# A change to a kernel

A Trainium2 kernel in raw Bass. Each change is traced through the code before it is run; then its result is given, and at the end why.

## The inputs

From the reference program:

~~~python
kernel_name = 'mk_xattn_ffn_d2_seqx_r8_625b05'
~~~

The reference program's inputs, by name, type and shape:

~~~text
x: float32 [32, 64, 256]
ctx_2048: float32 [32, 64, 256]
mask_BxS2_bk0: bool [32, 64]
L0_xattn_W_q: float32 [64, 64]
L0_xattn_W_k: float32 [64, 64]
L0_xattn_W_v: float32 [64, 64]
L0_xattn_W_o: float32 [64, 64]
L0_ffn_gate_w: float32 [16, 256]
L0_ffn_w1: float32 [16, 176, 256]
L0_ffn_b1: float32 [16, 176]
L0_ffn_w2: float32 [16, 256, 176]
L0_ffn_b2: float32 [16, 256]
L0_ffn_w3: float32 [16, 176, 256]
L0_ffn_b3: float32 [16, 176]
L0_ffn_sw1: float32 [352, 256]
L0_ffn_sb1: float32 [352]
L0_ffn_sw2: float32 [256, 352]
L0_ffn_sb2: float32 [256]
L0_ffn_sw3: float32 [352, 256]
L0_ffn_sb3: float32 [352]
L1_ffn_gate_w: float32 [256, 32]
L1_ffn_wg: float32 [32, 256, 96]
L1_ffn_wu: float32 [32, 256, 96]
L1_ffn_wd: float32 [32, 96, 256]
L1_ffn_sg: float32 [256, 192]
L1_ffn_su: float32 [256, 192]
L1_ffn_sd: float32 [192, 256]
~~~

## The kernel

This version passes the check below. Parts that the changes do not touch are left out, as marked.

~~~python
import concourse.bass as bass
from concourse import mybir
from contextlib import ExitStack
F32 = mybir.dt.float32
BF16 = mybir.dt.bfloat16
U32 = mybir.dt.uint32
I32 = mybir.dt.int32
U8 = mybir.dt.uint8
ALU = mybir.AluOpType
ACT = mybir.ActivationFunctionType
AX_X = mybir.AxisListType.X
P = 128
B, S, D = 32, 64, 256
TOKENS = B * S
NT = TOKENS // P
# ... lines 16 to 19 left out
DEST = D
WEIGHT = D + 1
ROW = D + 2
LIST = TOKENS + P
RING = 8
# ... lines 25 to 27 left out
        self.n, self.experts, self.top, self.f, self.fchunk = n, experts, top, f, fchunk
        self.bias = bias
        self.shared, self.fs = shared, fs
# ... lines 31 to 41 left out
def exists(tile, count):
    return not isinstance(tile, int) or 0 <= tile < count
def wait_reuse(eng, sem, tile, lag, each=1):
    if not isinstance(tile, int) or tile - lag >= 0:
        eng.wait_ge(sem, (tile - lag + 1) * each)
def hold(eng, m):
    eng.sem_inc(m.s_held, 1)
def pipeline(eng, step, tiles, unroll, lead, lag, load=None):
# ... lines 50 to 80 left out
def program(nc, a, out):
    ctx = ExitStack()
    with ctx:
        def sb(name, shape, dt=F32):
            return ctx.enter_context(nc.sbuf_tensor(name, shape, dt))
# ... lines 86 to 91 left out
        m.w_out = sb("w_out", [96, 32 * D])
# ... lines 93 to 98 left out
        m.b2 = sb("b2", [17, D])
# ... lines 100 to 108 left out
        m.dest = [sb("dest0", [P, NT, 2], I32), sb("dest1", [P, NT, 6], I32)]
        m.zrow = [sb("zrow0", [P, ROW]), sb("zrow1", [P, ROW])]
        m.tab = sb("tab", [1, 3, P + 2 * TAB_PAD], I32)
        m.bank = [ctx.enter_context(nc.psum_tensor(f"bank{i}", [P, 512], F32)) for i in range(6)]
# ... lines 113 to 121 left out
        with nc.sbuf_tensor("bias_in", [P, 16 * 352], F32) as m.bias_in:
# ... lines 123 to 131 left out
def load_experts(eng, m, a, l, part):
    s, n = m.sem_weights[l.n], l.experts // NT
    w_in, w_out = (a["w13"], a["w2"]) if l.n == 0 else (a["wgu"], a["wd"])
# ... lines 135 to 142 left out
def setup(nc, m, a):
    ctx = ExitStack()
    with ctx:
# ... lines 146 to 150 left out
        it = ctx.enter_context(nc.sbuf_tensor("iota_tmp", [P, 6 * 32 + 1], I32))
        with nc.Block() as block:
# ... lines 153 to 177 left out
            def _(pool):
# ... lines 179 to 197 left out
                for l in LAYERS:
                    k, e = l.top, l.experts
                    g.iota(m.dest[l.n][:, :, :], pattern=[[P * k, NT], [1, k]], base=0, channel_multiplier=k)
                    numbers = it[:, 0:k * e].rearrange("p (k e) -> p k e", k=k)
# ... lines 202 to 212 left out
Q, H = 0, 1
class Norms:
    def __init__(self, nc, ctx, m, name, h_lag):
        sb = lambda n, shape: ctx.enter_context(nc.sbuf_tensor(f"{name}_{n}", [P, 2] + shape, F32))
# ... lines 217 to 223 left out
        self.s_out = [sem("normed_q"), sem("normed_h")]
# ... lines 225 to 228 left out
def norm_stats(nc, dve, m, n, u, j, side, x):
    hold(dve, m)
    nc.vector.bn_stats(n.stats[:, j % 2, side, :], x).then_inc(n.s_stats[side], 1)
# ... lines 232 to 249 left out
def norm_shift(nc, dve, m, n, u, j):
    if n.sides(u, j):
        dve.wait_ge(n.s_rstd, u * 2 + j + 2)
        nc.vector.scalar_tensor_tensor(n.shift[:, j % 2, :], n.mv[:, j % 2, :, 0], -1.0, n.rstd[:, j % 2, :],
                                       ALU.mult, ALU.mult).then_inc(n.s_shift, 1)
def norm_apply(nc, act, m, n, u, j, side, x, readers):
# ... lines 256 to 260 left out
    nc.scalar.activation(n.out[side][:, b, :], x, ACT.Identity, bias=n.shift[:, j % 2, side:side + 1],
                         scale=n.rstd[:, j % 2, side:side + 1]).then_inc(n.s_out[side], 1)
def token_rows(m, t):
    return m.x[:, bass.ds(t, 1), :].rearrange("p o n -> p (o n)")
class Router:
    def __init__(self, nc, ctx, m, l, bank):
        e, k = l.experts, l.top
        name = f"route{l.n}"
        sb = lambda n, shape, dt=F32: ctx.enter_context(nc.sbuf_tensor(f"{name}_{n}", [P, 2] + shape, dt))
        sem = lambda n: m.phase.take(f"{name}_{n}")
        self.l, self.bank = l, bank
# ... lines 272 to 277 left out
        self.lg, self.top, self.negm = sb("logits", [e]), sb("top8", [8]), sb("neg_max", [1])
        self.idx = sb("index8", [8], U32)
        self.oh = sb("onehot", [k, e])
        self.sel = sb("chosen", [e], BF16)
        self.cum = ctx.enter_context(nc.sbuf_tensor(f"{name}_chosen_before", [P, e], BF16))
        self.place, self.prod = sb("place", [e]), sb("place_of_choice", [k, e])
        self.slot = sb("slot", [k], U32)
        self.cw = sb("weights_row", [17])
        self.cwk = sb("weight_of_choice", [2, 16])
        self.ex, self.sum, self.rs = sb("exps", [e]), sb("sum", [1]), sb("rsum", [1])
        self.ew, self.wt = sb("top_exps", [k]), sb("weights", [k])
        self.pay = sb("rows", [k, ROW])
        self.s_hT_ps, self.s_hT_sb, self.s_logits, self.s_lg, self.s_top, self.s_negm = sem("hT_ps"), sem("hT_sb"), sem("logits"), sem("lg"), sem("top"), sem("negm")
        self.s_idx, self.s_oh, self.s_sel, self.s_cum, self.s_rank, self.s_place = sem("idx"), sem("oh"), sem("sel"), sem("cum"), sem("rank"), sem("place")
        self.s_prod, self.s_slot, self.s_exps, self.s_w1, self.s_w2, self.s_w3 = sem("prod"), sem("slot"), sem("exps"), sem("w1"), sem("w2"), sem("w3")
        self.s_w4, self.s_weights, self.s_cwprod, self.s_cw, self.s_rows, self.s_dest = sem("w4"), sem("weights"), sem("cwprod"), sem("cw"), sem("rows"), sem("dest")
        self.s_sent = [sem("sent_even"), sem("sent_odd")]
        self.s_cwT_ps, self.s_cwT = sem("weightsT_ps"), sem("weightsT_sb")
        self.s_counts, self.s_tab, self.s_rows_ps, self.s_tables = sem("counts"), sem("table_steps"), sem("table_rows_ps"), sem("tables")
        tb = lambda n, shape, dt=F32: ctx.enter_context(nc.sbuf_tensor(f"{name}_{n}", shape, dt))
        self.nf, self.ni, self.ti, self.tf = tb("n", [P, e]), tb("n_int", [P, e], I32), tb("tiles_int", [P, e], I32), tb("tiles", [P, e])
        self.ends, self.le, self.step, self.ls = tb("ends", [P, e]), tb("le", [P, e]), tb("step", [P, e]), tb("le_step", [P, e])
        self.onesf = tb("ones", [P, e])
        self.col = tb("col", [P, 4])
def first_small(eng, m, t):
    if isinstance(t, int) and t == 0:
        eng.wait_ge(m.sem_small, m.small_count)
def router_pe_transpose(nc, pe, m, r, h, s_h, t, b):
    pe.wait_ge(s_h, t + 1)
    wait_reuse(pe, r.s_hT_sb, t, 1)
# ... lines 308 to 314 stand in the diff
def router_act_hT(nc, act, m, r, s_gu, t, b):
    act.wait_ge(r.s_hT_ps, t + 1)
    wait_reuse(act, s_gu, t, 2)
# ... lines 318 to 329 stand in the diff
    hold(dve, m)
    v.max(r.top[:, b, :], r.lg[:, b, :]).then_inc(r.s_top, 1)
def router_dve_index(nc, dve, m, r, t, b):
    v = nc.vector
    dve.wait_ge(r.s_top, t + 1)
    hold(dve, m)
    v.max_index(r.idx[:, b, :], r.top[:, b, :], r.lg[:, b, :]).then_inc(r.s_idx, 1)
    v.tensor_scalar(r.negm[:, b, :], r.top[:, b, 0:1], -1.0, None, ALU.mult).then_inc(r.s_negm, 1)
def router_dve_onehot(nc, dve, m, r, t, b):
    l = r.l
    dve.wait_ge(r.s_idx, t + 1)
    nc.vector.tensor_tensor(r.oh[:, b, :, :], m.iota_e[l.n][:, :, :], r.idx[:, b, 0:l.top].unsqueeze(2).to_broadcast([P, l.top, l.experts]),
                            ALU.is_equal).then_inc(r.s_oh, 1)
def router_dve_chosen(nc, dve, m, r, t, b):
    dve.wait_ge(r.s_oh, t + 1)
    with nc.allow_low_precision("sums of ones"):
        nc.vector.tensor_reduce(r.sel[:, b, :], r.oh[:, b, :, :].rearrange("p k e -> p e k"), AX_X, ALU.add).then_inc(r.s_sel, 1)
def router_act_exps(nc, act, m, r, t, b):
    l = r.l
    act.wait_ge(r.s_negm, t + 1)
    wait_reuse(act, r.s_weights, t, 2)
    if l.n == 0:
        nc.scalar.activation(r.ex[:, b, :], r.lg[:, b, :], ACT.Exp, bias=r.negm[:, b, :], accum_out=r.sum[:, b, :])
        nc.scalar.activation(r.ew[:, b, :], r.top[:, b, 0:l.top], ACT.Exp, bias=r.negm[:, b, :]).then_inc(r.s_exps, 1)
    else:
        nc.scalar.activation(r.ew[:, b, :], r.top[:, b, 0:l.top], ACT.Exp, scale=-1.0).then_inc(r.s_exps, 1)
def router_pe_rank(nc, pe, m, r, t, b):
    pe.wait_ge(r.s_sel, t + 1)
# ... lines 358 to 410 stand in the diff
    pool.wait_ge(r.s_weights, t + 1)
    pool.wait_ge(r.s_slot, t + 1)
    pool.wait_ge(r.s_dest, t + 1)
    hold(pool, m)
    for k in choices:
        pool.indirect_dma_start(m.lists[r.l.n][:, :], bass.IndirectOffsetOnAxis(ap=r.slot[:, b, k:k + 1], axis=0),
# ... lines 417 to 422 stand in the diff
    act.wait_ge(r.s_cwT_ps, t + 1)
    wait_reuse(act, s_z, t, 2)
    nc.scalar.activation(r.cwT[:, b, :], r.cwT_ps, ACT.Copy).then_inc(r.s_cwT, 1)
def router_pe_tables(nc, pe, m, r):
    pe.wait_ge(r.s_cum, NT + 1)
    pe.wait_ge(r.s_place, NT)
    nc.tensor.matmul(r.count_ps, m.ones[:, :], r.cum[:, :], start=True, stop=True).then_inc(r.s_counts, 1)
# ... lines 430 to 434 left out
def router_dve_tables(nc, dve, m, r):
    v, l = nc.vector, r.l
    e = l.experts
# ... lines 438 to 463 left out
    v.scalar_tensor_tensor(m.tab[:, 1, parts], r.tf[0:1, :], float(P), m.list0[l.n][0:1, :], ALU.mult, ALU.add).then_inc(r.s_tables, 1)
# ... lines 465 to 468 left out
class Shared:
    def __init__(self, nc, ctx, m, l):
# ... lines 471 to 473 left out
        self.gates, self.ups, self.out = m.pair[:, 0, :], m.pair[:, 1, :], m.pair[:, :, 3 * P:4 * P]
        self.act = ctx.enter_context(nc.sbuf_tensor(f"{name}_tanh", [P, 2, self.chunks, P], F32))
        self.hid = ctx.enter_context(nc.sbuf_tensor(f"{name}_hidden", [P, 2, self.chunks, P], F32))
        self.s_gu, self.s_act, self.s_hid, self.s_z, self.s_x = sem("gate_up_ps"), sem("tanh_done"), sem("hidden_done"), sem("out_ps"), sem("added")
        self.s_silu = sem("silu_done")
        self.groups = self.chunks if l.bias else 1
        if l.bias:
            self.biased = ctx.enter_context(nc.sbuf_tensor(f"{name}_gates", [P, 2, self.chunks, P], F32))
    def places(self, bank):
        return bank[0:self.l.shared[0][1], 0:self.chunks * P].rearrange("p (c n) -> p c n", c=self.chunks)
def shared_pe_in(nc, pe, m, s, r, t, b):
    wait_reuse(pe, s.s_hid, t, 1, s.groups)
    wait_reuse(pe, s.s_x, t, 1)
    for c, (f0, fs) in enumerate(s.l.shared):
        for half, bank in ((0, s.gates), (1, s.ups)):
            for d in range(DC):
                last = nc.tensor.matmul(bank[0:fs, c * P:(c + 1) * P], m.sw_in[s.l.n][:, d, half * s.l.fs + f0:half * s.l.fs + f0 + fs], r.hT[:, b, d, :],
                                        start=(d == 0), stop=(d == DC - 1))
    last.then_inc(s.s_gu, 1)
def shared_act(nc, act, m, s, t, b):
    act.wait_ge(s.s_gu, t + 1)
    wait_reuse(act, s.s_hid, t, 2, s.groups)
    if s.l.bias:
        for c, (f0, fs) in enumerate(s.l.shared):
            gate = s.gates[0:fs, c * P:(c + 1) * P]
            nc.scalar.activation(s.act[0:fs, b, c, :], gate, ACT.Tanh, bias=m.sbias[0:fs, c, 2:3], scale=0.5)
            last = nc.scalar.activation(s.biased[0:fs, b, c, :], gate, ACT.Identity, bias=m.sbias[0:fs, c, 0:1])
        last.then_inc(s.s_act, 1)
# ... lines 502 to 521 stand in the diff
    pe.wait_ge(s.s_hid, (t + 1) * s.groups)
    wait_reuse(pe, s.s_x, t, 1)
    if l.bias:
        pe.wait_ge(r.s_cwT, t + 1)
    for half in range(2):
        cols = slice(half * P, half * P + P)
        if l.bias:
            nc.tensor.matmul(s.out[:, half, :], r.cwT[:, b, :], m.b2[:, cols], start=True, stop=False)
        for c, (f0, fs) in enumerate(l.shared):
            last = nc.tensor.matmul(s.out[:, half, :], s.hid[0:fs, b, c, :], m.sw_out[l.n][0:fs, c, cols],
                                    start=(c == 0 and not l.bias), stop=(c == s.chunks - 1))
    last.then_inc(s.s_z, 1)
def shared_dve_add(nc, dve, m, s, t):
    dve.wait_ge(s.s_z, t + 1)
    tokens = token_rows(m, t).rearrange("p (h n) -> p h n", h=2)
    nc.vector.tensor_tensor(tokens, s.out, tokens, ALU.add).then_inc(s.s_x, 1)
def attend_heads(nc, m, a):
    l = LAYERS[0]
    ctx = ExitStack()
    with ctx:
        def sb(name, shape, dt=F32):
            return ctx.enter_context(nc.sbuf_tensor(name, shape, dt))
# ... lines 544 to 550 left out
        sh = Shared(nc, ctx, m, l)
# ... lines 552 to 554 left out
        sm, pr, pT = sb("scores", [P, 2, 512]), sb("probs", [P, 2, 512]), sb("probsT", [P, 2, 512])
# ... lines 556 to 560 left out
        s_bias, s_halved = m.sem_weights[0], sem("weights_halved")
        s_qk, s_v = sem("qk_ps"), sem("v_ps")
        s_q_sb, s_k_sb, s_v_sb = sem("q_sb"), sem("k_sb"), sem("v_sb")
        s_sc, s_max, s_sub, s_exp = sem("scores_ps"), sem("row_max"), sem("scores_less_max"), sem("probs_done")
        s_pT, s_pT_sb, s_o, s_rec, s_on, s_z = sem("probsT_ps"), sem("probsT_sb"), sem("attended_ps"), sem("recip_done"), sem("attended_sb"), sem("z_done")
        s_y, s_x1 = sem("y_ps"), sem("x1_done")
        BH = P // HC
        with nc.Block() as block:
            @block.tensor
            def _(pe):
                mm = nc.tensor.matmul
                def project_qk(t, b, u):
                    pe.wait_ge(s_ctx[b], u * 16 + 16)
                    pe.wait_ge(n.s_out[Q], t + 1)
                    wait_reuse(pe, s_q_sb, t, 1)
                    wait_reuse(pe, s_k_sb, t, 1)
                    for c in range(DC):
                        mm(q_ps[:, c * P:(c + 1) * P], n.out[Q][:, b, c * P:(c + 1) * P], m.wq, start=True, stop=True)
                        last = mm(k_ps[:, c * P:(c + 1) * P], ctxt[:, b, c * P:(c + 1) * P], m.wk, start=True, stop=True)
                    last.then_inc(s_qk, 1)
# ... lines 581 to 584 left out
                def scores(t, b):
                    pe.wait_ge(s_q_sb, t + 1)
                    pe.wait_ge(s_k_sb, t + 1)
                    wait_reuse(pe, s_sub, t, 1)
                    for batch in range(2):
                        for c in range(DC):
                            last = mm(s_ps[64 * batch:64 * batch + 64, c * 256:(c + 1) * 256], qT[:, b, c, batch, :],
                                      kB[:, b, c, batch, :, :], start=True, stop=True)
                    last.then_inc(s_sc, 1)
                def turn_probs(t, b):
                    pe.wait_ge(s_exp, t + 1)
                    wait_reuse(pe, s_pT_sb, t, 1)
                    for g in range(4):
                        last = nc.tensor.transpose(pT_ps[:, g * P:(g + 1) * P], pr[:, b, g * P:(g + 1) * P], m.ident[:, :])
                    last.then_inc(s_pT, 1)
# ... lines 600 to 608 left out
                    last.then_inc(s_o, 1)
                def output(t, b):
                    pe.wait_ge(s_z, t + 1)
                    wait_reuse(pe, s_x1, t, 1)
                    pe.wait_ge(s_v_sb, min(t + 2, NT) if isinstance(t, int) else t + 2)
                    mm(y_ps[:, 0:D], m.wo, z[:, b, :], start=True, stop=True).then_inc(s_y, 1)
                def step(u, j):
                    t, b, u0 = tile_of(u, j, 0)
# ... lines 617 to 641 stand in the diff
                        router_pe_rank(nc, pe, m, r, t3, b3)
                        shared_pe_in(nc, pe, m, sh, r, t3, b3)
                pe.wait_ge(s_init, 3)
                pipeline(pe, step, NT, 2, 0, 4)
                router_pe_tables(nc, pe, m, r)
            @block.scalar
            def _(act):
                copy = lambda o, i: nc.scalar.activation(o, i, ACT.Copy)
                def keep_qk(t, b):
                    act.wait_ge(s_qk, t + 1)
                    wait_reuse(act, s_sc, t, 2)
                    copy(qT[:, b, :, :, :], q_ps[:, 0:D].rearrange("p (c a s) -> p c a s", c=DC, a=2)).then_inc(s_q_sb, 1)
                    for h in range(HC):
                        rows = slice(BH * h, BH * h + BH)
                        last = copy(kB[rows, b, :, :, h, :], k_ps[rows, 0:D].rearrange("p (c a s) -> p c a s", c=DC, a=2))
                    last.then_inc(s_k_sb, 1)
                def keep_probsT(t, b):
                    act.wait_ge(s_pT, t + 1)
                    wait_reuse(act, s_o, t, 2)
                    copy(pT[:, b, :], pT_ps[:, :]).then_inc(s_pT_sb, 1)
                def keep_v(t, b):
                    act.wait_ge(s_v, t + 1)
                    wait_reuse(act, s_o, t, 2)
                    for batch in range(2):
                        for par in range(2):
                            src = v_ps[64 * batch:64 * batch + 64, :].rearrange("p (g h n) -> p g h n", g=4, h=2)[:, :, par, :]
                            last = copy(vB[64 * par:64 * par + 64, b, batch, :, HD * par:HD * par + HD], src)
                    last.then_inc(s_v_sb, 1)
                def exps(t, b):
                    act.wait_ge(s_sub, t + 1)
                    wait_reuse(act, s_pT, t, 2)
                    nc.scalar.activation(pr[:, b, :], sm[:, b, :], ACT.Exp, scale=float(HD) ** -0.5).then_inc(s_exp, 1)
                def apply(u, j, side, readers):
                    if side in n.sides(u, j):
                        norm_apply(nc, act, m, n, u, j, side, token_rows(m, n.tile(u, j, side)[0]), readers)
                def step(u, j):
                    t, b, _u = tile_of(u, j, 0)
# ... lines 679 to 693 stand in the diff
                    if exists(t3, NT):
                        router_act_exps(nc, act, m, r, t3, b3)
                        router_act_rows(nc, act, m, r, n.out[H], t3, b3, u3)
# ... lines 697 to 706 stand in the diff
            def _(pool):
                def subtract(t, b):
                    pool.wait_ge(s_on, 2 * t + 2)
                    wait_reuse(pool, s_y, t, 2)
                    nc.gpsimd.tensor_tensor(z[:, b, :], n.out[Q][:, b, :], on[:, b, :], ALU.subtract).then_inc(s_z, 1)
                def step(u, j):
                    t1, b1, _u = tile_of(u, j, -1)
                    t4, b4, _u = tile_of(u, j, -4)
                    if exists(t4, NT):
                        router_pool_send(nc, pool, m, r, t4, b4, range(l.top))
                    norm_rstd(nc, pool, m, n, u, j)
                    if exists(t1, NT):
                        subtract(t1, b1)
                pipeline(pool, step, NT, 2, 1, 4)
                for b in range(2):
                    pool.wait_ge(r.s_sent[b], 16 * l.top * NT // 2)
            @block.vector
            def _(dve):
                v = nc.vector
                def scores_less_max(t, b):
                    dve.wait_ge(s_sc, t + 1)
                    heads = s_ps[:, :].rearrange("p (h e) -> p h e", h=HEADS)
                    v.tensor_reduce(negmax[:, b, :], heads, AX_X, ALU.max, negate=True).then_inc(s_max, 1)
                    dve.wait_ge(s_max, t + 1)
                    wait_reuse(dve, s_exp, t, 2)
                    v.tensor_tensor(sm[:, b, :].rearrange("p (h e) -> p h e", h=HEADS), heads,
                                    negmax[:, b, :].unsqueeze(2).to_broadcast([P, HEADS, S]), ALU.add).then_inc(s_sub, 1)
                w = 2 * HD + 2
                attended = o_ps[:, 0:4 * w].rearrange("p (g w) -> p g w", g=4)
                def recip_sums(t, b):
                    dve.wait_ge(s_o, t + 1)
                    v.reciprocal(rec[:, b, :].rearrange("p (g h) -> p g h", g=4), attended[:, :, 2 * HD:w]).then_inc(s_rec, 1)
                def divide(t, b, par):
                    dve.wait_ge(s_rec, t + 1)
                    wait_reuse(dve, s_z, t, 2)
                    v.tensor_tensor(on[:, b, :].rearrange("p (g h n) -> p g h n", g=4, h=2)[:, :, par, :], attended[:, :, HD * par:HD * par + HD],
                                    rec[:, b, :].rearrange("p (g h) -> p g h", g=4)[:, :, par:par + 1].to_broadcast([P, 4, HD]), ALU.mult).then_inc(s_on, 1)
                def residual(t):
                    dve.wait_ge(s_y, t + 1)
                    v.tensor_tensor(token_rows(m, t), y_ps[:, 0:D], token_rows(m, t), ALU.add).then_inc(s_x1, 1)
                def step(u, j):
                    t0, b0, u0 = tile_of(u, j, 1)
                    t, b, _u = tile_of(u, j, 0)
                    t1, b1, _u = tile_of(u, j, -1)
                    t2, b2, _u = tile_of(u, j, -2)
                    t3, b3, u3 = tile_of(u, j, -3)
                    t4, b4, _u = tile_of(u, j, -4)
                    if exists(t2, NT):
                        residual(t2)
                    if exists(t0, NT):
                        dve.wait_ge(s_in[b0], u0 * 16 + 16)
                        norm_stats(nc, dve, m, n, u, j, Q, token_rows(m, t0))
                    if exists(t2, NT):
                        dve.wait_ge(s_x1, t2 + 1)
# ... lines 761 to 792 stand in the diff
                        v.tensor_scalar(m.sw_out[0][0:fs, c, :], m.sw_out[0][0:fs, c, :], 0.5, None, ALU.mult)
                    v.tensor_scalar(m.sw_out[1][:, :, :], m.sw_out[1][:, :, :], 0.5, None, ALU.mult).then_inc(s_halved, 1)
                v.memset(sh.act[:, :, :, :], 0.0)
                v.memset(sh.biased[:, :, :, :], 0.0)
                v.memset(n.mv[:, :, :, :], 1.0)
                for op in (v.memset(kB[:, :, :, :, :, :], 0.0), v.memset(vB[:, :, :, :, :], 0.0)):
                    op.then_inc(s_init, 1)
# ... lines 800 to 804 left out
                v.memset(r.cw[:, :, 16:17], 1.0)
# ... lines 806 to 809 left out
            def _(sp):
                def load_tokens(t, b):
                    wait_reuse(sp, n.s_stats[Q], t, 2)
                    sp.dma_start(m.x[:, bass.ds(t, 1), :].rearrange("p o d -> p (o d)"), a["x"][bass.ds(t * P, P), :]).then_inc(s_in[b], 16)
                def load_context(t, b):
                    wait_reuse(sp, s_v, t, 2)
                    sp.dma_start(ctxt[:, b, :], a["ctx"][bass.ds(t * P, P), :]).then_inc(s_ctx[b], 16)
                def step(u, j):
                    t0, b0, _u = tile_of(u, j, 2)
# ... lines 819 to 825 left out
                sp.dma_start(m.bias_in[:, :], a["b13"].rearrange("(o n) -> o n", o=1).to_broadcast([P, 16 * 352])).then_inc(s_bias, 16)
def experts(nc, m, l):
    ctx = ExitStack()
    with ctx:
        def sb(name, shape, dt=F32):
            return ctx.enter_context(nc.sbuf_tensor(f"moe{l.n}_{name}", shape, dt))
# ... lines 832 to 835 left out
        w_out = w_out_view(m, l)
        rows, y = sb("rows", [P, RING, ROW]), sb("y", [P, RING, D])
        xT, hT = sb("rowsT", [P, 2, DC, P]), sb("hiddenT", [fc, 2, kc, P])
        gu, sil, hid = sb("gate_up", [P, 2, 2 * f]), sb("silu", [P, 2, f]), sb("hidden", [P, 2, f])
        s_in, s_out = [sem(f"rows_in{i}") for i in range(RING)], [sem(f"rows_out{i}") for i in range(RING)]
        s_xT_ps, s_xT, s_gu_ps, s_gu = sem("rowsT_ps"), sem("rowsT_sb"), sem("gate_up_ps"), sem("gate_up_sb")
# ... lines 842 to 995 left out
def attend_masked(nc, m, a):
    l0, l = LAYERS
    ctx = ExitStack()
    with ctx:
        def sb(name, shape, dt=F32):
            return ctx.enter_context(nc.sbuf_tensor("masked_" + name, shape, dt))
        def sem(name):
            return m.phase.take("masked_" + name)
        qT_ps, kT_ps, s_ps, pT_ps, o_ps, h_ps = m.bank
        n = Norms(nc, ctx, m, "norm1", 1)
        r = Router(nc, ctx, m, l, h_ps)
        sh = Shared(nc, ctx, m, l)
        res = sb("results", [P, 2, l0.top * D])
        qT, kT, pT = sb("qT", [P, 2, D]), sb("kT", [P, 2, D]), sb("probsT", [P, 2, P])
        sm, pr = sb("scores", [P, 2, S]), sb("probs", [P, 2, P])
# ... lines 1011 to 1016 left out
        s_add, s_sum = sem("first_added"), sem("all_added")
        s_qT, s_qT_sb, s_kT_sb, s_sc, s_sm, s_filled, s_max, s_exp = (
            sem("qT_ps"), sem("qT_sb"), sem("kT_sb"), sem("scores_ps"), sem("scores_sb"), sem("scores_filled"), sem("row_max"), sem("probs_done"))
        s_rec, s_valid, s_pT, s_pT_sb, s_o, s_x = sem("recip_done"), sem("scale_done"), sem("probsT_ps"), sem("probsT_sb"), sem("out_ps"), sem("x_done")
        with nc.Block() as block:
            @block.sync
            def _(sp):
# ... lines 1024 to 1032 left out
                def step(u, j):
                    t0, b0, _u = tile_of(u, j, 2)
                    t, b, _u = tile_of(u, j, 1)
                    t1, b1, _u = tile_of(u, j, 0)
# ... lines 1037 to 1045 left out
            def _(pe):
# ... lines 1047 to 1056 left out
                def scores(t, b):
                    pe.wait_ge(s_qT_sb, t + 1)
                    pe.wait_ge(s_kT_sb, t + 1)
                    wait_reuse(pe, s_sm, t, 1)
                    for batch in range(2):
                        rows = slice(64 * batch, 64 * batch + 64)
                        for c in range(DC):
                            cols = slice(c * P + 64 * batch, c * P + 64 * batch + 64)
                            last = mm(s_ps[rows, 0:S], qT[:, b, cols], kT[:, b, cols], start=(c == 0), stop=(c == DC - 1))
                    last.then_inc(s_sc, 1)
                def turn_probs(t, b):
                    pe.wait_ge(s_exp, t + 1)
                    wait_reuse(pe, s_pT_sb, t, 1)
                    nc.tensor.transpose(pT_ps[:, 0:P], pr[:, b, :], m.ident[:, :]).then_inc(s_pT, 1)
# ... lines 1071 to 1075 left out
                def step(u, j):
                    t, b, u0 = tile_of(u, j, 0)
                    t1, b1, u1 = tile_of(u, j, -1)
                    t2, b2, _u = tile_of(u, j, -2)
                    t3, b3, _u = tile_of(u, j, -3)
                    t4, b4, _u = tile_of(u, j, -4)
# ... lines 1082 to 1103 left out
            def _(act):
                copy = lambda o, i: nc.scalar.activation(o, i, ACT.Copy)
                def keep_qT(t, b):
                    act.wait_ge(s_qT, t + 1)
                    wait_reuse(act, s_sc, t, 2)
                    copy(qT[:, b, :], qT_ps[:, 0:D]).then_inc(s_qT_sb, 1)
                def exps(t, b):
                    act.wait_ge(s_max, t + 1)
                    wait_reuse(act, s_pT, t, 2)
                    wait_reuse(act, s_valid, t, 2)
                    for batch in range(2):
                        rows = slice(64 * batch, 64 * batch + 64)
# ... lines 1116 to 1121 stand in the diff
                    copy(pT[:, b, :], pT_ps[:, 0:P]).then_inc(s_pT_sb, 1)
                def apply(u, j, side, readers):
                    if side in n.sides(u, j):
                        norm_apply(nc, act, m, n, u, j, side, token_rows(m, n.tile(u, j, side)[0]), readers)
                def step(u, j):
                    t, b, _u = tile_of(u, j, 0)
                    t1, b1, _u = tile_of(u, j, -1)
                    t2, b2, u2 = tile_of(u, j, -2)
# ... lines 1130 to 1135 stand in the diff
                        router_act_hT(nc, act, m, r, sh.s_gu, t2, b2)
# ... lines 1137 to 1149 stand in the diff
            def _(pool):
                def step(u, j):
                    t3, b3, _u = tile_of(u, j, -3)
                    half = l.top // 2
                    if exists(t3, NT):
                        router_pool_send(nc, pool, m, r, t3, b3, range(half))
                    norm_rstd(nc, pool, m, n, u, j)
                    if exists(t3, NT):
                        router_pool_send(nc, pool, m, r, t3, b3, range(half, l.top))
                pipeline(pool, step, NT, 2, 1, 3)
                for b in range(2):
                    pool.wait_ge(r.s_sent[b], 16 * l.top * NT // 2)
            @block.vector
            def _(dve):
                v = nc.vector
                def add_results(t, b, u):
                    dve.wait_ge(s_res[b], u * 16 + 16)
# ... lines 1167 to 1176 stand in the diff
                    v.scalar_tensor_tensor(sm[:, b, :], s_ps[:, 0:S], float(D) ** -0.5, keep[:, bass.ds(t, 1), :].rearrange("p o s -> p (o s)"),
                                           ALU.mult, ALU.mult).then_inc(s_sm, 1)
                    dve.wait_ge(s_sm, t + 1)
                    v.tensor_tensor(sm[:, b, :], sm[:, b, :], fill[:, bass.ds(t, 1), :].rearrange("p o s -> p (o s)"), ALU.add).then_inc(s_filled, 1)
                    dve.wait_ge(s_filled, t + 1)
                    v.tensor_reduce(negmax[:, b, :], sm[:, b, :], AX_X, ALU.max, negate=True).then_inc(s_max, 1)
                def recip_sums(t, b):
                    dve.wait_ge(s_exp, t + 1)
                    v.reciprocal(rec[:, b, :], sums[:, b, :]).then_inc(s_rec, 1)
                    dve.wait_ge(s_rec, t + 1)
                    v.tensor_tensor(rec[:, b, :], rec[:, b, :], valid[:, bass.ds(t, 1)], ALU.mult).then_inc(s_valid, 1)
                def residual(t, b):
                    dve.wait_ge(s_valid, t + 1)
                    dve.wait_ge(s_o, t + 1)
                    v.scalar_tensor_tensor(token_rows(m, t), o_ps[:, 0:D], rec[:, b, :], token_rows(m, t), ALU.mult, ALU.add).then_inc(s_x, 1)
                def step(u, j):
                    t0, b0, u0 = tile_of(u, j, 1)
                    t, b, _u = tile_of(u, j, 0)
                    t1, b1, _u = tile_of(u, j, -1)
# ... lines 1196 to 1232 stand in the diff
                dve.wait_ge(s_mask, 1)
                v.tensor_scalar(fill[:, :, :], keep[:, :, :], -1.0, 1e30, ALU.add, ALU.mult)
                v.tensor_reduce(valid[:, :], keep[:, :, :], AX_X, ALU.max).then_inc(s_mask, 1)
                dve.wait_ge(s_mask, 2)
                v.memset(r.cum[:, :], 0.0).then_inc(r.s_cum, 1)
                pipeline(dve, step, NT, 2, 1, 4)
                router_dve_tables(nc, dve, m, r)
def finish(nc, m, out):
    l = LAYERS[1]
    ctx = ExitStack()
    with ctx:
        def sem(name):
            return m.phase.take("finish_" + name)
        res = ctx.enter_context(nc.sbuf_tensor("finish_results", [P, 2, l.top * D], F32))
        part = ctx.enter_context(nc.sbuf_tensor("finish_sums", [P, 2, 3 * D], F32))
        s_res = [sem("results_even"), sem("results_odd")]
        s_a, s_b, s_c, s_d = sem("six_to_three"), sem("three_to_two"), sem("two_to_one"), sem("summed")
        s_out = sem("stored")
        with nc.Block() as block:
            @block.sync
            def _(sp):
                def load(u, j):
# ... lines 1255 to 1258 left out
                    sp.dma_start(res[:, b, :], m.res[1][bass.ds(t * (P * l.top), P * l.top), :].rearrange("(p k) d -> p (k d)", k=l.top)).then_inc(s_res[b], 16)
                pipeline(sp, load, NT, 2, 0, 0)
            @block.vector
            def _(dve):
                v = nc.vector
                def step(u, j):
# ... lines 1265 to 1269 left out
                    v.tensor_tensor(part[:, b, :], res[:, b, 0:3 * D], res[:, b, 3 * D:6 * D], ALU.add).then_inc(s_a, 1)
                    dve.wait_ge(s_a, t + 1)
                    v.tensor_tensor(xt, xt, part[:, b, 0:D], ALU.add).then_inc(s_b, 1)
                    v.tensor_tensor(part[:, b, D:2 * D], part[:, b, D:2 * D], part[:, b, 2 * D:3 * D], ALU.add).then_inc(s_c, 1)
                    dve.wait_ge(s_b, t + 1)
                    dve.wait_ge(s_c, t + 1)
                    v.tensor_tensor(xt, xt, part[:, b, D:2 * D], ALU.add).then_inc(s_d, 1)
                pipeline(dve, step, NT, 2, 0, 0)
            @block.scalar
            def _(act):
                with act.Fori(0, NT) as t:
                    act.wait_ge(s_d, t + 1)
                    act.dma_start(out.rearrange("(t p) d -> p t d", p=P)[:, bass.ds(t, 1), :], m.x[:, bass.ds(t, 1), :]).then_inc(s_out, 16)
                act.wait_ge(s_out, 16 * NT)
# ... lines 1284 to 1315 left out
~~~

## The check

Each version is built for the chip and then run in the instruction-level simulator with its race detector on. The run must end, and the outputs must be finite and agree with the reference within bounds. A version can fail by a data race, a semaphore race, a deadlock, NaN or inf, wrong values, a read of memory that it has not written, or a refusal by the build. The simulator fills memory that was never written with NaN and refuses most reads of bytes that still belong to an earlier tile.

## Change 1, to the kernel above

~~~diff
--- before.py
+++ after.py
@@ -308,7 +308,7 @@
     wait_reuse(pe, r.s_lg, t, 1)
     wait_reuse(pe, r.s_place, t, 1)
     if r.l.bias:
-        wait_reuse(pe, r.s_cwT, t, 1)
+        wait_reuse(pe, r.s_cwT, t, 2)
     for c in range(DC):
         last = nc.tensor.transpose(r.bank[:, c * P:(c + 1) * P], h[:, b, c * P:(c + 1) * P], m.ident[:, :])
     last.then_inc(r.s_hT_ps, 1)
@@ -318,12 +318,16 @@
     nc.scalar.activation(r.hT[:, b, :, :], r.bank[:, 0:D].rearrange("p (c n) -> p c n", c=DC), ACT.Copy).then_inc(r.s_hT_sb, 1)
 def router_pe_logits(nc, pe, m, r, t, b):
     pe.wait_ge(r.s_hT_sb, t + 1)
+    if r.l.bias:
+        wait_reuse(pe, r.s_cwT, t, 1)
     for c in range(DC):
         last = nc.tensor.matmul(r.logits_ps, r.hT[:, b, c, :], m.gate[r.l.n][:, c, :], start=(c == 0), stop=(c == DC - 1))
     last.then_inc(r.s_logits, 1)
 def router_dve_top(nc, dve, m, r, t, b):
     v = nc.vector
     dve.wait_ge(r.s_logits, t + 1)
+    if r.l.bias:
+        wait_reuse(dve, r.s_cwT, t, 1)
     wait_reuse(dve, r.s_exps, t, 2)
     v.tensor_copy(r.lg[:, b, :], r.logits_ps).then_inc(r.s_lg, 1)
     dve.wait_ge(r.s_lg, t + 1)
@@ -358,53 +362,72 @@
     pe.wait_ge(r.s_cum, t + 1)
     nc.tensor.matmul(r.rank_ps, m.upper[:, :], r.sel[:, b, :], start=True, stop=False)
     nc.tensor.matmul(r.rank_ps, m.ones[:, :], r.cum[:, :], start=False, stop=True).then_inc(r.s_rank, 1)
-def router_dve_place(nc, dve, m, r, t, b, u):
+def router_dve_place(nc, dve, m, r, t, b):
     v, l = nc.vector, r.l
-    e, k = l.experts, l.top
     dve.wait_ge(r.s_rank, t + 1)
     if l.bias:
         wait_reuse(dve, r.s_cwT, t, 1)
     v.tensor_tensor(r.place[:, b, :], r.rank_ps, m.list0[l.n][:, :], ALU.add).then_inc(r.s_place, 1)
     with nc.allow_low_precision("counts up to the number of tiles"):
         v.tensor_tensor(r.cum[:, :], r.cum[:, :], r.sel[:, b, :], ALU.add).then_inc(r.s_cum, 1)
+def router_dve_place_of_choice(nc, dve, m, r, t, b):
     dve.wait_ge(r.s_place, t + 1)
-    v.tensor_tensor(r.prod[:, b, :, :], r.oh[:, b, :, :], r.place[:, b, :].unsqueeze(1).to_broadcast([P, k, e]), ALU.mult).then_inc(r.s_prod, 1)
-    dve.wait_ge(r.s_exps, t + 1)
-    if l.n == 0:
+    nc.vector.tensor_tensor(r.prod[:, b, :, :], r.oh[:, b, :, :], r.place[:, b, :].unsqueeze(1).to_broadcast([P, r.l.top, r.l.experts]),
+                            ALU.mult).then_inc(r.s_prod, 1)
+def wait_sent(eng, r, t, b, u):
+    if not isinstance(t, int) or t >= 2:
+        eng.wait_ge(r.s_sent[b], u * (16 * r.l.top))
+def router_dve_slot(nc, dve, m, r, t, b, u):
+    dve.wait_ge(r.s_prod, t + 1)
+    wait_sent(dve, r, t, b, u)
+    with nc.allow_low_precision("whole numbers"):
+        nc.vector.tensor_reduce(r.slot[:, b, :], r.prod[:, b, :, :], AX_X, ALU.add).then_inc(r.s_slot, 1)
+def router_dve_dest(nc, dve, m, r, t, b, u):
+    wait_sent(dve, r, t, b, u)
+    nc.vector.tensor_copy(r.pay[:, b, :, DEST:DEST + 1].bitcast(I32), m.dest[r.l.n][:, bass.ds(t, 1), :].rearrange("p o k -> p k o")).then_inc(r.s_dest, 1)
+def weight_places(r, b):
+    return r.pay[:, b, :, WEIGHT:ROW].rearrange("p k o -> p (k o)")
+def router_dve_weights0(nc, dve, m, r, t, b, u, part):
+    v = nc.vector
+    if part == 0:
+        dve.wait_ge(r.s_exps, t + 1)
         v.reciprocal(r.rs[:, b, :], r.sum[:, b, :]).then_inc(r.s_w1, 1)
+        wait_sent(dve, r, t, b, u)
+        dve.wait_ge(r.s_w1, t + 1)
+        v.tensor_scalar(weight_places(r, b), r.ew[:, b, :], r.rs[:, b, :], None, ALU.mult).then_inc(r.s_weights, 1)
     else:
-        v.tensor_scalar(r.wt[:, b, :], r.ew[:, b, :], 1.0, None, ALU.add).then_inc(r.s_w1, 1)
-    dve.wait_ge(r.s_prod, t + 1)
-    if not isinstance(t, int) or t >= 2:
-        dve.wait_ge(r.s_sent[b], u * (16 * k))
-    with nc.allow_low_precision("whole numbers"):
-        v.tensor_reduce(r.slot[:, b, :], r.prod[:, b, :, :], AX_X, ALU.add).then_inc(r.s_slot, 1)
-    v.tensor_copy(r.pay[:, b, :, DEST:DEST + 1].bitcast(I32), m.dest[l.n][:, bass.ds(t, 1), :].rearrange("p o k -> p k o")).then_inc(r.s_dest, 1)
-    dve.wait_ge(r.s_w1, t + 1)
-    w_out = r.pay[:, b, :, WEIGHT:ROW].rearrange("p k o -> p (k o)")
-    if l.n == 0:
-        v.tensor_scalar(w_out, r.ew[:, b, :], r.rs[:, b, :], None, ALU.mult).then_inc(r.s_weights, 1)
         dve.wait_ge(r.s_weights, t + 1)
-        for c in range(k):
+        for c in range(r.l.top):
             last = v.tensor_scalar(r.cwk[:, b, c, :], r.oh[:, b, c, :], r.pay[:, b, c, WEIGHT:ROW], None, ALU.mult)
         last.then_inc(r.s_cwprod, 1)
         dve.wait_ge(r.s_cwprod, t + 1)
         wait_reuse(dve, r.s_cwT_ps, t, 2)
-        v.tensor_tensor(r.cw[:, b, 0:e], r.cwk[:, b, 0, :], r.cwk[:, b, 1, :], ALU.add).then_inc(r.s_cw, 1)
+        v.tensor_tensor(r.cw[:, b, 0:r.l.experts], r.cwk[:, b, 0, :], r.cwk[:, b, 1, :], ALU.add).then_inc(r.s_cw, 1)
+def router_dve_weights1(nc, dve, m, r, t, b, u, part):
+    v = nc.vector
+    wt, total = r.wt[:, b, :], r.sum[:, b, :]
+    if part == 0:
+        dve.wait_ge(r.s_exps, t + 1)
+        v.tensor_scalar(wt, r.ew[:, b, :], 1.0, None, ALU.add).then_inc(r.s_w1, 1)
+    elif part == 1:
+        dve.wait_ge(r.s_w1, t + 1)
+        v.reciprocal(wt, wt).then_inc(r.s_w2, 1)
+    elif part == 2:
+        dve.wait_ge(r.s_w2, t + 1)
+        v.tensor_reduce(total, wt, AX_X, ALU.add).then_inc(r.s_w3, 1)
+    elif part == 3:
+        dve.wait_ge(r.s_w3, t + 1)
+        v.tensor_scalar(total, total, 1e-20, None, ALU.add).then_inc(r.s_w4, 1)
+    elif part == 4:
+        dve.wait_ge(r.s_w4, t + 1)
+        v.reciprocal(r.rs[:, b, :], total).then_inc(r.s_cwprod, 1)
     else:
-        v.reciprocal(r.wt[:, b, :], r.wt[:, b, :]).then_inc(r.s_w2, 1)
-        dve.wait_ge(r.s_w2, t + 1)
-        v.tensor_reduce(r.sum[:, b, :], r.wt[:, b, :], AX_X, ALU.add).then_inc(r.s_w3, 1)
-        dve.wait_ge(r.s_w3, t + 1)
-        v.tensor_scalar(r.sum[:, b, :], r.sum[:, b, :], 1e-20, None, ALU.add).then_inc(r.s_w4, 1)
-        dve.wait_ge(r.s_w4, t + 1)
-        v.reciprocal(r.rs[:, b, :], r.sum[:, b, :]).then_inc(r.s_cwprod, 1)
         dve.wait_ge(r.s_cwprod, t + 1)
-        v.tensor_scalar(w_out, r.wt[:, b, :], r.rs[:, b, :], None, ALU.mult).then_inc(r.s_weights, 1)
+        wait_sent(dve, r, t, b, u)
+        v.tensor_scalar(weight_places(r, b), wt, r.rs[:, b, :], None, ALU.mult).then_inc(r.s_weights, 1)
 def router_act_rows(nc, act, m, r, h, t, b, u):
     k = r.l.top
-    if not isinstance(t, int) or t >= 2:
-        act.wait_ge(r.s_sent[b], u * (16 * k))
+    wait_sent(act, r, t, b, u)
     nc.scalar.activation(r.pay[:, b, :, 0:D], h[:, b, :].unsqueeze(1).to_broadcast([P, k, D]), ACT.Copy).then_inc(r.s_rows, 1)
 def router_pool_send(nc, pool, m, r, t, b, choices):
     pool.wait_ge(r.s_rows, t + 1)
@@ -417,6 +440,7 @@
                                 r.pay[:, b, k, :], None).then_inc(r.s_sent[b], 16)
 def router_pe_weights(nc, pe, m, r, t, b):
     pe.wait_ge(r.s_cw, t + 1)
+    pe.wait_ge(r.s_hT_sb, min(t + 2, NT) if isinstance(t, int) else t + 2)
     wait_reuse(pe, r.s_cwT, t, 1)
     nc.tensor.matmul(r.cwT_ps, r.cw[:, b, :], m.ident[:, :], start=True, stop=True).then_inc(r.s_cwT_ps, 1)
 def router_act_weights(nc, act, m, r, s_z, t, b):
@@ -502,20 +526,20 @@
     else:
         fs = s.l.shared[0][1]
         nc.scalar.activation(s.act[0:fs, b, :, :], s.places(s.gates), ACT.Tanh, scale=0.5).then_inc(s.s_act, 1)
+def shared_dve_silu(nc, dve, m, s, t, b):
+    dve.wait_ge(s.s_act, t + 1)
+    rows = slice(0, P if s.l.bias else s.l.shared[0][1])
+    gates = s.biased[:, b, :, :] if s.l.bias else s.places(s.gates)
+    nc.vector.scalar_tensor_tensor(s.act[rows, b, :, :], s.act[rows, b, :, :], 1.0, gates, ALU.add, ALU.mult).then_inc(s.s_silu, 1)
 def shared_dve_hidden(nc, dve, m, s, t, b):
     wait_reuse(dve, s.s_z, t, 2)
+    dve.wait_ge(s.s_silu, t + 1)
     if s.l.bias:
-        dve.wait_ge(s.s_act, t + 1)
-        nc.vector.scalar_tensor_tensor(s.act[:, b, :, :], s.act[:, b, :, :], 1.0, s.biased[:, b, :, :], ALU.add, ALU.mult).then_inc(s.s_silu, 1)
-        dve.wait_ge(s.s_silu, t + 1)
         for c, (f0, fs) in enumerate(s.l.shared):
             nc.vector.scalar_tensor_tensor(s.hid[0:fs, b, c, :], s.ups[0:fs, c * P:(c + 1) * P], m.sbias[0:fs, c, 1:2],
                                            s.act[0:fs, b, c, :], ALU.add, ALU.mult).then_inc(s.s_hid, 1)
     else:
         fs = s.l.shared[0][1]
-        dve.wait_ge(s.s_act, t + 1)
-        nc.vector.scalar_tensor_tensor(s.act[0:fs, b, :, :], s.act[0:fs, b, :, :], 1.0, s.places(s.gates), ALU.add, ALU.mult).then_inc(s.s_silu, 1)
-        dve.wait_ge(s.s_silu, t + 1)
         nc.vector.tensor_tensor(s.hid[0:fs, b, :, :], s.act[0:fs, b, :, :], s.places(s.ups), ALU.mult).then_inc(s.s_hid, 1)
 def shared_pe_out(nc, pe, m, s, r, t, b):
     l = s.l
@@ -617,25 +641,25 @@
                     t1, b1, _u = tile_of(u, j, -1)
                     t3, b3, _u = tile_of(u, j, -3)
                     t4, b4, _u = tile_of(u, j, -4)
+                    if exists(t1, NT):
+                        turn_probs(t1, b1)
+                    if exists(t3, NT):
+                        first_small(pe, m, t3)
+                        router_pe_transpose(nc, pe, m, r, n.out[H], n.s_out[H], t3, b3)
+                    if exists(t, NT):
+                        project_qk(t, b, u0)
                     if exists(t4, NT):
                         router_pe_weights(nc, pe, m, r, t4, b4)
                     if exists(t, NT):
-                        project_qk(t, b, u0)
-                    if exists(t1, NT):
-                        turn_probs(t1, b1)
-                    if exists(t3, NT):
-                        first_small(pe, m, t3)
-                        router_pe_transpose(nc, pe, m, r, n.out[H], n.s_out[H], t3, b3)
-                    if exists(t, NT):
                         project_v(t, b)
                     if exists(t3, NT):
                         router_pe_logits(nc, pe, m, r, t3, b3)
                     if exists(t1, NT):
                         attend(t1, b1)
+                    if exists(t, NT):
+                        scores(t, b)
                     if exists(t4, NT):
                         shared_pe_out(nc, pe, m, sh, r, t4, b4)
-                    if exists(t, NT):
-                        scores(t, b)
                     if exists(t1, NT):
                         output(t1, b1)
                     if exists(t3, NT):
@@ -679,15 +703,19 @@
                     t1, b1, _u = tile_of(u, j, -1)
                     t3, b3, u3 = tile_of(u, j, -3)
                     t4, b4, _u = tile_of(u, j, -4)
+                    if exists(t1, NT):
+                        keep_probsT(t1, b1)
+                    if exists(t3, NT):
+                        first_small(act, m, t3)
+                        router_act_hT(nc, act, m, r, sh.s_gu, t3, b3)
+                    if exists(t4, NT):
+                        if isinstance(t4, int) and t4 == 0:
+                            act.wait_ge(s_halved, 1)
+                        shared_act(nc, act, m, sh, t4, b4)
                     if exists(t4, NT):
                         router_act_weights(nc, act, m, r, sh.s_z, t4, b4)
                     if exists(t, NT):
                         keep_qk(t, b)
-                    if exists(t1, NT):
-                        keep_probsT(t1, b1)
-                    if exists(t3, NT):
-                        first_small(act, m, t3)
-                        router_act_hT(nc, act, m, r, sh.s_gu, t3, b3)
                     if exists(t, NT):
                         keep_v(t, b)
                     apply(u, j, H, [r.s_hT_ps, r.s_rows])
@@ -697,10 +725,6 @@
                     apply(u, j, Q, [s_qk, s_z])
                     if exists(t, NT):
                         exps(t, b)
-                    if exists(t3, NT):
-                        if isinstance(t3, int) and t3 == 0:
-                            act.wait_ge(s_halved, 1)
-                        shared_act(nc, act, m, sh, t3, b3)
                 act.wait_ge(s_init, 3)
                 pipeline(act, step, NT, 2, 1, 4)
             @block.gpsimd
@@ -761,32 +785,39 @@
                         norm_stats(nc, dve, m, n, u, j, H, token_rows(m, t2))
                     norm_mean(nc, dve, m, n, u, j)
                     norm_var(nc, dve, m, n, u, j)
-                    if exists(t4, NT):
-                        shared_dve_hidden(nc, dve, m, sh, t4, b4)
                     norm_shift(nc, dve, m, n, u, j)
                     if exists(t3, NT):
                         if isinstance(t3, int) and t3 == 0:
                             first_small(dve, m, t3)
                             halve()
                         router_dve_top(nc, dve, m, r, t3, b3)
+                        router_dve_dest(nc, dve, m, r, t3, b3, u3)
+                        router_dve_index(nc, dve, m, r, t3, b3)
                     if exists(t1, NT):
                         recip_sums(t1, b1)
                     if exists(t3, NT):
-                        router_dve_index(nc, dve, m, r, t3, b3)
+                        router_dve_onehot(nc, dve, m, r, t3, b3)
                     if exists(t1, NT):
                         divide(t1, b1, 0)
-                    if exists(t3, NT):
-                        router_dve_onehot(nc, dve, m, r, t3, b3)
-                    if exists(t1, NT):
                         divide(t1, b1, 1)
                     if exists(t3, NT):
                         router_dve_chosen(nc, dve, m, r, t3, b3)
                     if exists(t4, NT):
-                        shared_dve_add(nc, dve, m, sh, t4)
+                        shared_dve_silu(nc, dve, m, sh, t4, b4)
+                    if exists(t3, NT):
+                        router_dve_weights0(nc, dve, m, r, t3, b3, u3, 0)
+                    if exists(t4, NT):
+                        shared_dve_hidden(nc, dve, m, sh, t4, b4)
                     if exists(t, NT):
                         scores_less_max(t, b)
                     if exists(t3, NT):
-                        router_dve_place(nc, dve, m, r, t3, b3, u3)
+                        router_dve_weights0(nc, dve, m, r, t3, b3, u3, 1)
+                    if exists(t4, NT):
+                        shared_dve_add(nc, dve, m, sh, t4)
+                    if exists(t3, NT):
+                        router_dve_place(nc, dve, m, r, t3, b3)
+                        router_dve_place_of_choice(nc, dve, m, r, t3, b3)
+                        router_dve_slot(nc, dve, m, r, t3, b3, u3)
                 def halve():
                     for c, (f0, fs) in enumerate(l.shared):
                         v.tensor_scalar(m.sbias[0:fs, c, 2:3], m.sbias[0:fs, c, 0:1], 0.5, None, ALU.mult)
@@ -1116,6 +1147,9 @@
                         last = nc.scalar.activation(pr[rows, b, 64 * batch:64 * batch + 64], sm[rows, b, :], ACT.Exp,
                                                     bias=negmax[rows, b, :], accum_out=sums[rows, b, :])
                     last.then_inc(s_exp, 1)
+                def keep_kT(t, b):
+                    wait_reuse(act, s_sc, t, 2)
+                    copy(kT[:, b, :], kT_ps[:, 0:D]).then_inc(s_kT_sb, 1)
                 def keep_pT(t, b):
                     act.wait_ge(s_pT, t + 1)
                     wait_reuse(act, s_o, t, 2)
@@ -1130,6 +1164,7 @@
                     t3, b3, _u = tile_of(u, j, -3)
                     if exists(t, NT):
                         keep_qT(t, b)
+                        keep_kT(t, b)
                     if exists(t1, NT):
                         keep_pT(t1, b1)
                     if exists(t2, NT):
@@ -1137,13 +1172,12 @@
                     if exists(t, NT):
                         exps(t, b)
                     if exists(t2, NT):
+                        router_act_rows(nc, act, m, r, n.out[H], t2, b2, u2)
                         router_act_exps(nc, act, m, r, t2, b2)
                     apply(u, j, Q, [s_qT])
                     apply(u, j, H, [r.s_hT_ps, r.s_rows])
                     if exists(t3, NT):
                         shared_act(nc, act, m, sh, t3, b3)
-                    if exists(t2, NT):
-                        router_act_rows(nc, act, m, r, n.out[H], t2, b2, u2)
                 act.wait_ge(s_init, 1)
                 pipeline(act, step, NT, 2, 1, 3)
             @block.gpsimd
@@ -1167,10 +1201,6 @@
                     v.tensor_tensor(token_rows(m, t), token_rows(m, t), res[:, b, 0:D], ALU.add).then_inc(s_add, 1)
                     dve.wait_ge(s_add, t + 1)
                     v.tensor_tensor(token_rows(m, t), token_rows(m, t), res[:, b, D:2 * D], ALU.add).then_inc(s_sum, 1)
-                def keep_kT(t, b):
-                    dve.wait_ge(s_qT, t + 1)
-                    wait_reuse(dve, s_sc, t, 2)
-                    v.tensor_copy(kT[:, b, :], kT_ps[:, 0:D]).then_inc(s_kT_sb, 1)
                 def mask_scores(t, b):
                     dve.wait_ge(s_sc, t + 1)
                     wait_reuse(dve, s_exp, t, 2)
@@ -1196,37 +1226,51 @@
                     t2, b2, u2 = tile_of(u, j, -2)
                     t3, b3, _u = tile_of(u, j, -3)
                     t4, b4, _u = tile_of(u, j, -4)
-                    if exists(t, NT):
-                        keep_kT(t, b)
+                    def weights(part):
+                        if exists(t2, NT):
+                            router_dve_weights1(nc, dve, m, r, t2, b2, u2, part)
+                    if exists(t0, NT):
+                        add_results(t0, b0, u0)
                     if exists(t4, NT):
                         shared_dve_add(nc, dve, m, sh, t4)
                     if exists(t0, NT):
-                        add_results(t0, b0, u0)
+                        dve.wait_ge(s_sum, t0 + 1)
+                        norm_stats(nc, dve, m, n, u, j, Q, token_rows(m, t0))
                     if exists(t1, NT):
                         recip_sums(t1, b1)
                     if exists(t, NT):
                         mask_scores(t, b)
                     if exists(t1, NT):
                         residual(t1, b1)
-                    if exists(t0, NT):
-                        dve.wait_ge(s_sum, t0 + 1)
-                        norm_stats(nc, dve, m, n, u, j, Q, token_rows(m, t0))
-                    if exists(t1, NT):
                         dve.wait_ge(s_x, t1 + 1)
                         norm_stats(nc, dve, m, n, u, j, H, token_rows(m, t1))
                     norm_mean(nc, dve, m, n, u, j)
                     norm_var(nc, dve, m, n, u, j)
                     if exists(t2, NT):
                         router_dve_top(nc, dve, m, r, t2, b2)
-                    if exists(t2, NT):
+                        router_dve_dest(nc, dve, m, r, t2, b2, u2)
                         router_dve_index(nc, dve, m, r, t2, b2)
                     norm_shift(nc, dve, m, n, u, j)
                     if exists(t2, NT):
                         router_dve_onehot(nc, dve, m, r, t2, b2)
+                    weights(0)
+                    if exists(t2, NT):
                         router_dve_chosen(nc, dve, m, r, t2, b2)
-                        router_dve_place(nc, dve, m, r, t2, b2, u2)
+                    weights(1)
+                    if exists(t3, NT):
+                        shared_dve_silu(nc, dve, m, sh, t3, b3)
+                    weights(2)
+                    if exists(t2, NT):
+                        router_dve_place(nc, dve, m, r, t2, b2)
+                    weights(3)
                     if exists(t3, NT):
                         shared_dve_hidden(nc, dve, m, sh, t3, b3)
+                    if exists(t2, NT):
+                        router_dve_place_of_choice(nc, dve, m, r, t2, b2)
+                    weights(4)
+                    if exists(t2, NT):
+                        router_dve_slot(nc, dve, m, r, t2, b2, u2)
+                    weights(5)
                 v.memset(n.mv[:, :, :, :], 1.0)
                 v.memset(pr[:, :, :], 0.0).then_inc(s_init, 1)
                 v.tensor_scalar(keep[:, :, :], m.mask8[:, :, :], 1.0, None, ALU.mult).then_inc(s_mask, 1)
~~~

### Trace

1. Hunks in diff order.
 - `router_pe_transpose`: the `s_cwT` lag goes from 1 to 2.
 - `router_pe_logits` and `router_dve_top`: each gains a lag-1 `s_cwT` wait (router bank).
 - `router_dve_place` is split into place, place_of_choice, slot, dest, weights0 and weights1. The buffers are `place, cum, prod, slot, pay, wt, sum, rs, cwk, cw`. `wait_sent` is factored out.
 - `router_pe_weights`: new wait `s_hT_sb >= t+2`, capped at NT for an int.
 - `shared_dve_silu` is split out of `shared_dve_hidden` (`act`, `biased`, gates bank).
 - First phase, PE: turn_probs, transpose and project_qk now come before weights, and scores before shared_pe_out.
 - First phase, ACT: probsT and hT come first, and `shared_act` moves from t3 at the end to t4 near the front.
 - First phase, DVE: reordered.
 - Second phase: `keep_kT` moves from DVE to ACT, `router_act_rows` moves earlier, and DVE is reordered with six weight parts.

2. Router bank, layer 0, step t=8 (t3=5, t4=4). PE runs transpose(5), then weights(4), logits(5), rank(5). Is the bank free of ACT and DVE at each write?
 - transpose(5): `s_lg>=5` and `s_place>=5` mean DVE has finished logits(4) and rank(4). `s_cwT>=4` means ACT has read cwT(3). cwT(4) is not yet written. logits(4) had waited `s_hT_sb>=5`, so ACT's hT(4) read is over.
 - weights(4): `s_hT_sb>=6` means ACT has copied hT(5) out.
 - logits(5): `wait_reuse(pe, r.s_cwT, t, 1)` is `s_cwT>=5`, so cwT(4) is read.
 - rank(5) waits `s_sel>=6`, which follows lg(5).
 Every pair is ordered. Even if the columns overlapped, each region is consumed before the next write. The groups are closed one after another, so no `start=True` cuts an open accumulation.

3. Ends of that count. In the first steps t4 does not exist: transpose(0) and logits(0) with int tiles skip the `s_cwT` waits. transpose(1) skips lag 2 because 1-2<0; logits(1) waits `s_cwT>=1`, from weights(0) in the same step. At the last step t4=15 the int form waits min(17,16)=16, which is reached. In the loop t does not exceed 15, so t4 is at most 11 and t4+2 is at most 13. The count is reachable.

4. Deadlock in phase one, steady step t. Can a same-step cycle form?
 - PE weights(t4) needs ACT hT(t3), which follows keep_probsT(t1) from PE turn_probs(t1), PE's first action. hT(t3) needs PE transpose(t3), the second.
 - ACT then does `shared_act(t4)`, fed by `s_gu` of the previous PE step, then cwT(t4) from weights(t4). That releases logits(t3).
 - keep_qk(t) follows and releases scores(t).
 - DVE top(t3) follows logits; index gives `s_negm`; recip and divide follow attend(t1), which needs probsT and older v.
 - ACT exps(t3) needs `s_negm` and comes before ACT `exps(t)`. DVE weights0 part 0 waits `s_exps`, reachable before DVE gives `s_sub`.
 - hidden(t4) precedes scores_less_max(t), while PE issues scores(t) before shared_pe_out(t4), so neither waits on the other backwards.
 - shared_dve_add(t4) follows `s_z`; PE output(t1) needs Pool's subtract, fed by divide; rank(t3) needs chosen. shared_pe_in(t3) needs hid(t4) and added(t4), both before DVE place(t3), which waits on rank(t3).
 An order exists with no cycle.

5. `wait_sent` placed earlier, at dest(t3) on DVE. The value u*(16*top) counts all earlier tiles of that parity. Pool sends tile t-5 in its step t-1, needing rows, weights, slot and dest made in step t-2. The Pool steps before it need DVE divide and variance of step t-2. All lie behind DVE step t. For tiles 0 and 1 there is no wait and nothing was sent. The writes of DEST, WEIGHT, slot and rows to `pay` and `slot` all follow the full count, which the Trainium skill requires for DMA completion. This closes.

6. Same-engine dependencies on DVE; the Trainium skill says its drain does not make a read-after-write safe. place→prod waits `s_place`; prod→slot `s_prod`; sum→rs is fed by `s_exps`; rs→weights `s_w1`; weights→cwk `s_weights`; cwk→cw `s_cwprod`. In weights1: w1, w2, w3, w4, cwprod in turn, and part 5's read of `wt` is covered by part 2's `s_w2`. `oh` is covered by the `s_oh` wait in chosen, before prod and before cwk. `cum` and `sel` are covered through `s_rank`, since PE waited `s_cum` and `s_sel`. The reuse of `ew` and `sum` by ACT waits `s_weights` lag 2. None is missing.

7. `shared_act` at t4 with the `s_halved` test. Lines 50 to 80 are left out, so whether t4==0 is an int is not shown. If the test were skipped, would `sbias` column 2 be raced? shared_act(0) waits `s_gu>=1`; PE shared_pe_in(0) comes after rank(0), which waits `s_sel>=1`; DVE increments that after `halve()`, and later DVE waits chain between them. The write is ordered either way.

8. Pair banks. ACT now reads gates(t4) a step later. The next PE writer is shared_pe_out(t4), which waits `s_hid >= (t4+1)*groups`; hid follows silu, which waits `s_act`. So ACT's gate reads and DVE's gate and up reads are over. `act` is rewritten only after `s_hid` lag 2, and `hid` only after `s_z` lag 2, still present. Layer 0 silu uses all P rows of `act` and `biased`, both memset. Layer 1 uses rows 0:fs with one PSUM input each. This closes.

9. Other first-phase banks: project_qk now follows turn_probs. Its waits are `s_q_sb` and `s_k_sb` lag 1, covering ACT's reads of q and k. The bank layout is left out, but before the change turn_probs and transpose followed project_qk with no wait on keep_qk(t); sharing q with either would already have collided. The y/v pairing keeps its order and its `s_v_sb` wait.

10. `keep_kT` on ACT has no `s_qT` wait of its own. Does it read early? keep_qT, just before it on the same strict FIFO queue, executes `act.wait_ge(s_qT, t + 1)`, and the wait holds the queue. The kT buffer reuse waits `s_sc` lag 2. `s_kT_sb` still has one incrementer, and PE scores waits on it. PE's own reuse wait is in left-out lines, unchanged. PSUM read by ACT is legal.

11. Second-phase rows(t2) earlier on ACT: does it read `out[H]` before it is complete? router_act_hT(t2), earlier in the step, waits `s_hT_ps`, and PE had waited `s_out[H]`. The send wait for t-4 is met by Pool step t-1, whose inputs come from steps t-2 and t-1.

12. Second-phase cycle: silu(t3) now precedes place(t2). It needs ACT's last action, shared_act(t3), hence applies (DVE shift, earlier) and `s_gu`. ACT's `router_act_exps(t2)` needs `s_negm`, issued before. Place(t2) is needed by next-step transposes and sends. Rank(t2) needs chosen, which precedes silu. hidden(t3) still follows place(t2), as before, so PE's hidden order (lines left out) gains no new obligation there. add_results before shared_dve_add waits, apart from its own first add, only on result loads. No cycle found.

13. Call signatures match: `router_dve_place` loses `u` at both call sites, and the parts take `u3` or `u2`. No allocation grows. The riskiest new access is PE's cwT(t4) write into the bank from which ACT reads hT(t3). It is closed by the new `s_hT_sb` wait, and the following logits by the `s_cwT` lag-1 wait. No fault is left standing; the forecast is a pass, with residual risk in unprinted PE order.

Verdict before the run: it passes the check (chance of passing: 88 in 100).

### Result

The version failed with a data race.

~~~text
PsumBankConflict: PSUM bank conflict (core 0): PE WRITE(bank5) and the earlier DVE READ(bank5) both use PSUM bank 5, partitions 0-31, and nothing orders them: the earlier instruction is DVE instruction #548 and engine PE is only synchronized with DVE instructions through #547.
Prior Instruction I-2504 : DVE TensorTensor wait:S[route0_weightsT_sb]>=15 out=[dt.float32@route0_place_set+16:[[32, 128], [1, 16]]] in=[dt.float32@bank5_set+320:[[512, 128], [1, 16]], dt.float32@list0_0_set:[[16, 128], [1, 16]]] op=AluOpType.add  update:S[route0_place]++1
Current Instruction I-832 :  PE Matmult wait:S[route0_weightsT_sb]>=15 out=[dt.float32@bank5_set+384:[[512, 17], [1, 128]]] in=[dt.float32@ident_set:[[128, 128], [1, 128]], dt.float32@route0_weights_row_set+17:[[34, 128], [1, 17]]] start_tensor_calc=True stop_tensor_calc=True tile_size=(128, 32) tile_position=(0, 0)  update:S[route0_weightsT_ps]++1
~~~

## Trying a fix

The earlier instruction is DVE's place(15): it reads the rank columns of bank5, waits `route0_weightsT_sb` >= 15 and increments `route0_place`. The current one is PE's weights(15), in the step with t4=15. Its `s_cw` count of 16 comes from `router_dve_weights0` part 1, which the change put before `router_dve_place`; formerly `s_cw` followed that read on DVE. Until then `router_pe_transpose` for t4+1 supplied the order through `s_place` >= t4+1, but tile 16 does not exist, and `s_cwT` >= 15 and `s_hT_sb` >= 16 say nothing of place(15). Trace step 3 checked only that the last count is reachable. A repair can make weights(t) wait for place(t); doing so in `router_pe_weights` covers every tile and keeps the new DVE order. Its other bank readers are covered, and `router_pe_tables` already waits `s_place` >= NT.

~~~diff
--- before.py
+++ after.py
@@ -441,4 +441,5 @@
 def router_pe_weights(nc, pe, m, r, t, b):
     pe.wait_ge(r.s_cw, t + 1)
+    pe.wait_ge(r.s_place, t + 1)
     pe.wait_ge(r.s_hT_sb, min(t + 2, NT) if isinstance(t, int) else t + 2)
     wait_reuse(pe, r.s_cwT, t, 1)
~~~

The new wait asks for place(15) before weights(15), so the bank read is over. Place(15) needs rank(15) and cwT(14), both issued in the previous PE step, so the count of 16 is reachable without a cycle; in earlier steps the transpose already waited for the same count. The remaining risk is a fault later in the run, mainly in the reordered second phase, whose bank waits are partly left out. A pass is likely. Chance of passing: 87 in 100.

The patched version passed the check.

The patched version passed, so the new wait orders the read before the write and no later fault shows in the simulator; it was not run on a chip. It cures the fault. It keeps the whole reorder, and on tiles 0 to 14 repeats a count that the transpose had already awaited. The forecast says "both issued in the previous PE step"; PE issues weights(14) there, but cwT(14) is ACT's copy.

## Why change 1 failed

The Trainium skill's PSUM page decides the case: the hardware does not arbitrate two engines on one bank and quadrant, whichever columns they touch. An overlap raises `PSUM_COLLISION` and can spoil data, so a chip is exposed if the two accesses coincide. Before the change, DVE's `dve.wait_ge(r.s_place, t + 1)` stood ahead of the `r.s_cw` increment, so the wait on `s_cw` covered the rank read as well.

The trace in hindsight. Step 2 went wrong. It concluded "Every pair is ordered" from a middle step, where transpose(5) waits `s_place>=5` before weights(4). For the weights matmul itself it named only `s_hT_sb`, which protects ACT's hT copy. It did not ask which wait covers place when there is no next transpose.

Step 3 did visit t4=15, but asked there only whether 16 is reachable. The printed condition `if exists(t3, NT)` removes transpose(16), and with it the wait for `s_place>=16`.

Step 13 repeats the error: the `s_hT_sb` wait does not close every access that precedes the cwT write, and "No fault is left standing" is false. It put the remaining risk in "unprinted PE order", while the lines at fault are printed.

To carry over. When a reorder moves a semaphore's increment ahead of a PSUM access that it used to cover, list every earlier access by another engine to that bank and quadrant, and check each against the waits that the later access has behind it, including at the last tile, where a wait made for the next tile is absent.
